# Two top-1 MoE feed-forwards around a gated decaying linear recurrence

A Trainium2 kernel in raw Bass, and a series of changes to it. Each change is traced through the code, then its result is given.

The kernel normalises 2048 token rows in four groups of 512, routes each row to one of eight experts, and adds the half-weighted expert output to `out`; a gated linear recurrence follows, and then a second routed feed-forward. Routing sorts tokens into 23 expert tiles through one-hot and weighted one-hot tables (`lane_oh`, `tile_tok`, `tile_w`) that the tensor engine contracts into row numbers and slot weights. In `ffn`, gpsimd gathers rows into a ring of six slots, the tensor engine transposes and multiplies, the scalar engine applies the ReLU, the vector engine copies expert weights and finishes the tiles, and gpsimd scatters them back with an add. The sync queue moves the inputs, the normalised rows and the residual stream. Every dependency between engines is ordered by an explicit semaphore, many of them with one copy for each of the two feed-forward passes, and the vector engine orders most of its own dependent steps through `order`.

## The inputs

The reference program's inputs, by name, type and shape:

~~~text
L0_attn_x: float32 [4, 512, 128]
L0_attn_Wq: float32 [128, 128]
L0_attn_Wv: float32 [128, 128]
L0_attn_Wo: float32 [128, 128]
L0_attn_Wg: float32 [128, 128]
L0_attn_beta: float32 [16]
L0_attn_ln_gamma: float32 [128]
L0_attn_ln_beta: float32 [128]
L0_ffn_w_router: float32 [128, 8]
L0_ffn_w1: float32 [8, 128, 512]
L0_ffn_b1: float32 [8, 512]
L0_ffn_w2: float32 [8, 512, 128]
L0_ffn_b2: float32 [8, 128]
~~~

## The kernel

This version passes the check below.

~~~python
from contextlib import ExitStack
import concourse.bass as bass
from concourse import mybir
ALU = mybir.AluOpType
ACT = mybir.ActivationFunctionType
AX_X = mybir.AxisListType.X
F32 = mybir.dt.float32
F16 = mybir.dt.float16
I32 = mybir.dt.int32
P = 128
H = 128
T = 2048
NT = T // P
SEQ = 512
NG = T // SEQ
TG = SEQ // P
E = 8
F = 512
FC = F // P
NJ = NT + E - 1
RING = 6
W1C = F + FC
EPS = 1e-5
W_SCALE = 4096.0
ROUND = 1.5 * 2.0 ** 23
C_ID, C_TRI, C_ONE, C_CENTER, C_IOTA, C_DEC, C_MASK, C_TOK = 0, 128, 256, 384, 512, 640, 648, 776
C_LANE = C_TOK + NT
C_ROUND = C_LANE + 1
C_SHARE = C_ROUND + 1 + E
C_END = C_SHARE + P
A_Q, A_V, A_G, A_O, A_GAMMA, A_BETA, A_DECAY, A_ROUTER = 0, 128, 256, 384, 512, 513, 514, 515
A_END = A_ROUTER + E
def program(nc, x, w1, w2, b2, attn, const, out):
    with ExitStack() as ctx:
        def sb(name, shape, dt=F32):
            return ctx.enter_context(nc.sbuf_tensor(name, shape, dt))
        def bank(name):
            return ctx.enter_context(nc.psum_tensor(name, [P, 512], F32))
        def sem(name):
            return ctx.enter_context(nc.semaphore(name))
        def sems(name, n):
            return [sem(f"{name}{i}") for i in range(n)]
        xn_dram = nc.dram_tensor("xn_rows", [T + P, H], F32, kind="Internal").ap()
        xn_rows = xn_dram[0:T, :].rearrange("(t p) h -> p t h", p=P)
        x_rows = x.rearrange("(t p) h -> p t h", p=P)
        out_rows = out.rearrange("(t p) h -> p t h", p=P)
        X = sb("X", [P, NT, H])
        XN = sb("XN", [P, NT, H])
        XT = sb("XT", [P, NG, SEQ])
        W1 = sb("W1", [P, E, W1C])
        W2 = sb("W2", [P, E, FC * H])
        B2 = sb("B2", [P, E, H])
        AW = sb("AW", [P, A_END])
        CST = sb("CST", [P, C_END])
        ident = CST[:, C_ID:C_ID + P]
        bns = sb("bns", [P, TG, 6])
        mv = sb("mv", [P, NT, 2])
        vare = sb("vare", [P, NT])
        rstd = sb("rstd", [P, NT])
        neg_half = sb("neg_half", [P, TG])
        nmr = sb("nmr", [P, NT])
        nmean = sb("nmean", [P, NT])
        router = sb("router", [P, E])
        logits = sb("logits", [P, NT, E])
        rmax = sb("rmax", [P, NT])
        z = sb("z", [P, NT, E])
        ez = sb("ez", [P, NT, E])
        ssum = sb("ssum", [P, NT])
        prob = sb("prob", [P, NT])
        half_w = sb("half_w", [P, NT])
        w_rest = sb("w_rest", [P, NT])
        w_parts = sb("w_parts", [P, NT, 3], F16)
        tile_w = sb("tile_w", [P, NT, 3, NJ], F16)
        w_sum = sb("w_sum", [P, NJ])
        w_of_slot = sb("w_of_slot", [P, NJ])
        key = sb("key", [P, NT, E])
        kmax = sb("kmax", [P, NT])
        oh = sb("oh", [P, E, NT])
        cnt = sb("cnt", [P, E])
        run = sb("run", [P, E, NT])
        part = sb("part", [P, 2 * E, NT])
        tiles = sb("tiles", [P, 1 + E])
        ends = sb("ends", [P, 1 + E])
        base = sb("base", [P, E])
        slot = sb("slot", [P, NT])
        slot_i = sb("slot_i", [P, NT], I32)
        lane_i = sb("lane_i", [P, NT], I32)
        tile_i = sb("tile_i", [P, NT], I32)
        lane_oh = sb("lane_oh", [P, NT, P], F16)
        tile_oh = sb("tile_oh", [P, NT, NJ], F16)
        tile_tok = sb("tile_tok", [P, NT, NJ], F16)
        unused = sb("unused", [P, NJ])
        row_of_slot = sb("row_of_slot", [P, NJ], I32)
        past = sb("past", [P, NJ, E])
        exp_f = sb("exp_f", [P, NJ])
        expert_of_tile = sb("expert_of_tile", [P, NJ], I32)
        xg = sb("xg", [P, RING, H])
        xgt = sb("xgt", [P, RING, P])
        w1c = sb("w1c", [P, RING, W1C])
        hid = sb("hid", [P, 2, F])
        yb = sb("yb", [P, 2, H])
        ys = sb("ys", [P, RING, H])
        decay_t = sb("decay_t", [P, 1])
        decay = sb("decay", [P, 1])
        decay_row = sb("decay_row", [P, SEQ])
        gb_half = sb("gb_half", [P, 2])
        state = sb("state", [P, 2, SEQ])
        yq = sb("yq", [P, 2, SEQ])
        th = sb("th", [P, 2, SEQ])
        gate2 = sb("gate2", [P, 2, SEQ])
        sq = sb("sq", [P, 2, SEQ])
        dg = sb("dg", [P, 2, SEQ])
        bg = sb("bg", [P, 2, SEQ])
        vary = sb("vary", [P, 2, TG])
        rstd_y = sb("rstd_y", [P, 2, TG])
        psT = [bank("psT0"), bank("psT1")]
        psH = [bank("psH0"), bank("psH1")]
        psY = [bank("psY0"), bank("psY1")]
        psR = bank("psR")
        psX = bank("psX")
        psV, psQ, psG, psD = psH[0], psH[1], psY[0], psY[1]
        def logit_bank(k, g):
            return (psH + psY)[g] if k == 0 else psT[g % 2]
        x_in = sems("x_in", NG)
        w1_in, w2_in, b2_in, aw_in, cst_in = sem("w1_in"), sem("w2_in"), sem("b2_in"), sem("aw_in"), sem("cst_in")
        order = sem("order")
        nh_set = sem("nh_set")
        var_sb, rstd_sb, xn_sb = sems("var_sb", 3), sems("rstd_sb", 3), sems("xn_sb", 3)
        xt_ps, xt_sb = sems("xt_ps", 3), sems("xt_sb", 3)
        logit_ps, z_sb, ez_sb, cnt_sb = sems("logit_ps", 2), sems("z_sb", 2), sems("ez_sb", 2), sems("cnt_sb", 2)
        pref_ps, hot_sb, row_ps, row_sb = sems("pref_ps", 2), sems("hot_sb", 2), sems("row_ps", 2), sems("row_sb", 2)
        exp_sb, xn_out = sems("exp_sb", 2), sems("xn_out", 2)
        logit_sb = sems("logit_sb", 2)
        pow_sb, spare_out, rw_ps, rw_sb = sem("pow_sb"), sem("spare_out"), sem("rw_ps"), sem("rw_sb")
        xg_in = [sems(f"xg_in{k}_", RING) for k in range(2)]
        y_out = [sems(f"y_out{k}_", RING) for k in range(2)]
        stream_out = sems("stream_out", 2)
        x_back = sems("x_back", NG)
        oht_sb, tok_sb = sems("oht_sb", 2), sems("tok_sb", 2)
        w_hot, w_ps, b_sb = sems("w_hot", 2), sems("w_ps", 2), sems("b_sb", 2)
        xg_ps, xg_sb, w1_sb, h_ps = sems("xg_ps", 2), sems("xg_sb", 2), sems("w1_sb", 2), sems("h_ps", 2)
        h_sb, y_ps, y_sb = sems("h_sb", 2), sems("y_ps", 2), sems("y_sb", 2)
        dt_sb, decay_sb = sem("dt_sb"), sem("decay_sb")
        v_ps, q_ps, g_ps, scan_sb, yq_sb = sem("v_ps"), sem("q_ps"), sem("g_ps"), sem("scan_sb"), sem("yq_sb")
        d_ps, th_sb, gate_sb, sq_sb, dg_sb, bg_sb = (sem("d_ps"), sem("th_sb"), sem("gate_sb"), sem("sq_sb"),
                                                     sem("dg_sb"), sem("bg_sb"))
        vy_ps, o_ps, vy_sb, ry_sb, x2_sb = sem("vy_ps"), sem("o_ps"), sem("vy_sb"), sem("ry_sb"), sem("x2_sb")
        def place(q, r):
            return q + r // RING, r % RING
        def ring_total(r):
            return 16 * len(range(r, NJ, RING))
        block = ctx.enter_context(nc.Block())
        @block.sync
        def _(sp):
            for g in range(NG):
                sp.dma_start(X[:, g * TG:(g + 1) * TG, :], x_rows[:, g * TG:(g + 1) * TG, :]).then_inc(x_in[g], 16)
                if g == 0:
                    sp.dma_start(CST[:, :], const).then_inc(cst_in, 16)
                    sp.dma_start(AW[:, :], attn).then_inc(aw_in, 16)
            sp.dma_start(W1[:, :, :].rearrange("p e n -> p (e n)"), w1).then_inc(w1_in, 16)
            sp.wait_ge(cst_in, 16)
            sp.dma_start(xn_dram[T:T + P, :], ident).then_inc(spare_out, 16)
            def store_xn(k, g):
                sp.wait_ge(xn_sb[2 * k], g + 1)
                sp.dma_start(xn_rows[:, g * TG:(g + 1) * TG, :],
                             XN[:, g * TG:(g + 1) * TG, :]).then_inc(xn_out[k], 16)
            def store_stream(k, g):
                sp.dma_start(out_rows[:, g * TG:(g + 1) * TG, :],
                             X[:, g * TG:(g + 1) * TG, :]).then_inc(stream_out[k], 16)
            for g in range(NG):
                store_xn(0, g)
            sp.dma_start(W2[:, :, :].rearrange("p e n -> p (e n)"), w2).then_inc(w2_in, 16)
            sp.dma_start(B2[:, :, :].rearrange("p e n -> p (e n)"), b2.partition_broadcast(P)).then_inc(b2_in, 16)
            for g in range(NG):
                store_stream(0, g)
            for r in range(RING):
                sp.wait_ge(y_out[0][r], ring_total(r))
            for g in range(NG):
                sp.dma_start(X[:, g * TG:(g + 1) * TG, :], out_rows[:, g * TG:(g + 1) * TG, :]).then_inc(x_back[g], 16)
            for g in range(NG):
                sp.wait_ge(x2_sb, g + 1)
                store_stream(1, g)
                store_xn(1, g)
            for r in range(RING):
                sp.wait_ge(y_out[1][r], ring_total(r))
        @block.gpsimd
        def _(pool):
            nc.gpsimd.memset(neg_half[:, :], -0.5).then_inc(nh_set, 1)
            pool.wait_ge(nh_set, 1)
            def rsqrt_x(n, g):
                c = slice(g * TG, (g + 1) * TG)
                pool.wait_ge(var_sb[n], g + 1)
                nc.gpsimd.tensor_tensor(rstd[:, c], vare[:, c], neg_half[:, :], ALU.pow).then_inc(pow_sb, 1)
                pool.wait_ge(pow_sb, n * NG + g + 1)
                nc.gpsimd.tensor_tensor(nmr[:, c], nmean[:, c], rstd[:, c], ALU.mult).then_inc(rstd_sb[n], 1)
            def rsqrt_y(b):
                pool.wait_ge(vy_sb, b + 1)
                nc.gpsimd.tensor_tensor(rstd_y[:, b % 2, :], vary[:, b % 2, :], neg_half[:, :],
                                        ALU.pow).then_inc(ry_sb, 1)
            def tile_tokens(k):
                pool.wait_ge(oht_sb[k], 1)
                nc.gpsimd.tensor_tensor(tile_tok[:, :, :], tile_oh[:, :, :],
                                        CST[:, C_TOK:C_TOK + NT].unsqueeze(2).broadcast_to([P, NT, NJ]),
                                        ALU.mult).then_inc(tok_sb[k], 1)
            def ffn(k):
                tile_tokens(k)
                pool.wait_ge(row_sb[k], 1)
                pool.wait_ge(xn_out[k], 16 * NG)
                def gather(j):
                    if j >= RING:
                        pool.wait_ge(xg_ps[k], j - RING + 1)
                    pool.indirect_dma_start(out=xg[:, j % RING, :], out_offset=None, in_=xn_dram,
                                            in_offset=bass.IndirectOffsetOnAxis(ap=row_of_slot[:, j:j + 1], axis=0)
                                            ).then_inc(xg_in[k][j % RING], 16)
                for j in range(RING):
                    gather(j)
                for j in range(NJ):
                    pool.wait_ge(y_sb[k], j + 1)
                    if j == 0:
                        pool.wait_ge(stream_out[k], 16 * NG)
                    pool.indirect_dma_start(out=out, in_=ys[:, j % RING, :], in_offset=None,
                                            out_offset=bass.IndirectOffsetOnAxis(ap=row_of_slot[:, j:j + 1], axis=0),
                                            bounds_check=T - 1, oob_is_err=False, compute_op=ALU.add
                                            ).then_inc(y_out[k][j % RING], 16)
                    if j + RING < NJ:
                        gather(j + RING)
            for g in range(NG):
                rsqrt_x(0, g)
            pool.wait_ge(spare_out, 16)
            ffn(0)
            for g in range(NG):
                rsqrt_x(1, g)
            for b in range(NG):
                rsqrt_y(b)
                rsqrt_x(2, b)
            ffn(1)
        @block.scalar
        def _(act):
            def evacuate(n, g):
                act.wait_ge(xt_ps[n], g + 1)
                nc.scalar.copy(XT[:, g, :], psT[g % 2][:, :]).then_inc(xt_sb[n], 1)
            def softmax_exp(k):
                act.wait_ge(z_sb[k], 1)
                nc.scalar.activation(ez[:, :, :], z[:, :, :], ACT.Exp).then_inc(ez_sb[k], 1)
            def normalise(n, g):
                act.wait_ge(rstd_sb[n], g + 1)
                for t in range(g * TG, (g + 1) * TG):
                    last = nc.scalar.activation(XN[:, t, :], X[:, t, :], ACT.Identity, scale=rstd[:, t:t + 1],
                                                bias=nmr[:, t:t + 1])
                last.then_inc(xn_sb[n], 1)
            def hidden(k, j, r):
                u = r % 2
                act.wait_ge(h_ps[k], j + 1)
                act.wait_ge(w1_sb[k], j + 1)
                for c in range(FC):
                    nc.scalar.activation(hid[:, u, c * P:(c + 1) * P], psH[u][:, c * P:(c + 1) * P], ACT.Relu,
                                         bias=w1c[:, r, F + c:F + c + 1]).then_inc(h_sb[k], 1)
            def ffn(k):
                with act.Fori(0, NJ // RING) as q:
                    for r in range(RING):
                        hidden(k, q * RING + r, r)
                for j in range(NJ - NJ % RING, NJ):
                    hidden(k, j, j % RING)
            def tanh_gate(b):
                act.wait_ge(g_ps, b + 1)
                nc.scalar.activation(th[:, b % 2, :], psG[:, :], ACT.Tanh, scale=0.5).then_inc(th_sb, 1)
            def square(b):
                act.wait_ge(d_ps, b + 1)
                nc.scalar.activation(sq[:, b % 2, :], psD[:, :], ACT.Square).then_inc(sq_sb, 1)
            def beta_gate(b):
                act.wait_ge(gate_sb, b + 1)
                nc.scalar.activation(bg[:, b % 2, :], gate2[:, b % 2, :], ACT.Copy,
                                     scale=gb_half[:, 1:2]).then_inc(bg_sb, 1)
            act.wait_ge(aw_in, 16)
            nc.scalar.activation(decay_t[:, :], AW[:, A_DECAY:A_DECAY + 1], ACT.Tanh, scale=0.5).then_inc(dt_sb, 1)
            for g in range(NG):
                evacuate(0, g)
                if g:
                    normalise(0, g - 1)
            normalise(0, NG - 1)
            softmax_exp(0)
            ffn(0)
            act.wait_ge(decay_sb, 1)
            normalise(1, 0)
            evacuate(1, 0)
            normalise(1, 1)
            evacuate(1, 1)
            tanh_gate(0)
            normalise(1, 2)
            square(0)
            beta_gate(0)
            tanh_gate(1)
            evacuate(1, 2)
            normalise(1, 3)
            for b in range(NG):
                if b + 1 < NG:
                    square(b + 1)
                    beta_gate(b + 1)
                if b + 2 < NG:
                    tanh_gate(b + 2)
                evacuate(2, b)
                if b + 3 < NG:
                    evacuate(1, b + 3)
                normalise(2, b)
            softmax_exp(1)
            ffn(1)
        @block.tensor
        def _(pe):
            def transpose_x(n, g, bank_read=None):
                pe.wait_ge(*((x_in[g], 16), (xn_sb[1], g + 1), (x2_sb, g + 1))[n])
                source = XN if n == 1 else X
                if bank_read:
                    pe.wait_ge(*bank_read)
                for i in range(TG):
                    last = nc.tensor.transpose(psT[g % 2][:, i * P:(i + 1) * P], source[:, g * TG + i, :], ident)
                last.then_inc(xt_ps[n], 1)
            def route(k, g):
                pe.wait_ge(xt_sb[2 * k], g + 1)
                for i in range(TG):
                    last = nc.tensor.matmul(logit_bank(k, g)[:, i * E:(i + 1) * E], XT[:, g, i * P:(i + 1) * P],
                                            router[:, :], start=True, stop=True)
                last.then_inc(logit_ps[k], 1)
            def slot_table(k):
                pe.wait_ge(cnt_sb[k], 1)
                nc.tensor.matmul(psX[:, 0:E], CST[:, C_TRI:C_TRI + P], cnt[:, :], start=True, stop=True)
                nc.tensor.matmul(psX[:, E:2 * E], CST[:, C_SHARE:C_SHARE + P], cnt[:, :],
                                 start=True, stop=True).then_inc(pref_ps[k], 1)
                pe.wait_ge(hot_sb[k], 1)
                pe.wait_ge(tok_sb[k], 1)
                for t in range(NT):
                    last = nc.tensor.matmul(psX[:, 2 * E:2 * E + NJ], lane_oh[:, t, :], tile_tok[:, t, :],
                                            start=(t == 0), stop=(t == NT - 1))
                last.then_inc(row_ps[k], 1)
            def slot_weights(k):
                pe.wait_ge(w_hot[k], 1)
                for t in range(NT):
                    last = nc.tensor.matmul(psR[:, 0:3 * NJ], lane_oh[:, t, :],
                                            tile_w[:, t, :, :].rearrange("p a j -> p (a j)"),
                                            start=(t == 0), stop=(t == NT - 1))
                last.then_inc(w_ps[k], 1)
            def turn(k, q, r):
                q, r = place(q, r)
                pe.wait_ge(xg_in[k][r], q * 16 + 16)
                nc.tensor.transpose(psT[r % 2][:, 0:P], xg[:, r, :], ident).then_inc(xg_ps[k], 1)
            def up(k, q, r):
                q, r = place(q, r)
                j, u = q * RING + r, r % 2
                pe.wait_ge(w1_sb[k], j + 1)
                pe.wait_ge(xg_sb[k], j + 1)
                for c in range(FC):
                    last = nc.tensor.matmul(psH[u][:, c * P:(c + 1) * P], w1c[:, r, c * P:(c + 1) * P],
                                            xgt[:, r, :], start=True, stop=True)
                last.then_inc(h_ps[k], 1)
            def down(k, q, r):
                j, u = q * RING + r, r % 2
                if not isinstance(j, int) or j >= 2:
                    pe.wait_ge(b_sb[k], j - 1)
                e = pe.value_load(expert_of_tile[0:1, bass.ds(j, 1)], min_val=0, max_val=E - 1)
                for c in range(FC):
                    pe.wait_ge(h_sb[k], j * FC + (c + 1))
                    last = nc.tensor.matmul(psY[u][:, 0:H], hid[:, u, c * P:(c + 1) * P],
                                            W2[:, bass.ds(e, 1), c * H:(c + 1) * H].rearrange("p e n -> p (e n)"),
                                            start=(c == 0), stop=(c == FC - 1))
                last.then_inc(y_ps[k], 1)
            def ffn(k):
                pe.wait_ge(exp_sb[k], 1)
                turn(k, 0, 0)
                turn(k, 0, 1)
                slot_weights(k)
                up(k, 0, 0)
                def steady(q, r):
                    turn(k, q, r + 2)
                    up(k, q, r + 1)
                    down(k, q, r)
                rounds = (NJ - 2) // RING
                for r in range(RING):
                    steady(0, r)
                with pe.Fori(1, rounds) as q:
                    for r in range(RING):
                        steady(q, r)
                for r in range(NJ - 2 - rounds * RING):
                    steady(rounds, r)
                q, r = divmod(NJ - 2, RING)
                up(k, q, r + 1)
                down(k, q, r)
                down(k, *place(q, r + 1))
            def project(b):
                pe.wait_ge(xt_sb[1], b + 1)
                for bank_, col, sem_, free in ((psV, A_V, v_ps, scan_sb), (psQ, A_Q, q_ps, yq_sb),
                                               (psG, A_G, g_ps, gate_sb)):
                    if b:
                        pe.wait_ge(free, b)
                    nc.tensor.matmul(bank_[:, :], AW[:, col:col + H], XT[:, b, :],
                                     start=True, stop=True).then_inc(sem_, 1)
            def centre(b):
                pe.wait_ge(yq_sb, b + 1)
                if b:
                    pe.wait_ge(dg_sb, b)
                nc.tensor.matmul(psD[:, :], CST[:, C_CENTER:C_CENTER + P], yq[:, b % 2, :],
                                 start=True, stop=True).then_inc(d_ps, 1)
            def project_out(b):
                pe.wait_ge(sq_sb, b + 1)
                pe.wait_ge(xt_sb[1], min(b + 3, NG))
                if b >= 2:
                    pe.wait_ge(logit_sb[1], b - 1)
                for i in range(TG):
                    last = nc.tensor.matmul(psT[b % 2][:, i:i + 1], sq[:, b % 2, i * P:(i + 1) * P],
                                            CST[:, C_ONE:C_ONE + 1], start=True, stop=True)
                last.then_inc(vy_ps, 1)
                if b:
                    pe.wait_ge(x2_sb, b)
                pe.wait_ge(dg_sb, b + 1)
                for i in range(TG):
                    nc.tensor.matmul(psR[:, i * P:(i + 1) * P], dg[:, b % 2, i * P:(i + 1) * P],
                                     AW[:, A_O:A_O + H], start=True, stop=True)
                pe.wait_ge(bg_sb, b + 1)
                for i in range(TG):
                    last = nc.tensor.matmul(psX[:, i * P:(i + 1) * P], bg[:, b % 2, i * P:(i + 1) * P],
                                            AW[:, A_O:A_O + H], start=True, stop=True)
                last.then_inc(o_ps, 1)
            pe.wait_ge(cst_in, 16)
            pe.wait_ge(aw_in, 16)
            nc.tensor.matmul(psX[:, 0:E], CST[:, C_CENTER:C_CENTER + P], AW[:, A_ROUTER:A_ROUTER + E],
                             start=True, stop=True).then_inc(rw_ps, 1)
            transpose_x(0, 0)
            transpose_x(0, 1)
            pe.wait_ge(rw_sb, 1)
            for g in range(NG):
                route(0, g)
                if g + 2 < NG:
                    transpose_x(0, g + 2, (xt_sb[0], g + 1))
            slot_table(0)
            pe.wait_ge(w2_in, 16)
            ffn(0)
            transpose_x(1, 0)
            project(0)
            transpose_x(1, 1)
            centre(0)
            project(1)
            transpose_x(1, 2, (xt_sb[1], 1))
            for b in range(NG):
                project_out(b)
                if b + 1 < NG:
                    centre(b + 1)
                if b + 2 < NG:
                    project(b + 2)
                transpose_x(2, b, (vy_sb, b + 1))
                if b + 3 < NG:
                    transpose_x(1, b + 3, (xt_sb[1], b + 2))
                route(1, b)
            slot_table(1)
            ffn(1)
        @block.vector
        def _(dve):
            steps = [0]
            def mark(ins):
                steps[0] += 1
                ins.then_inc(order, 1)
                return steps[0]
            def step(ins):
                dve.wait_ge(order, mark(ins))
            def over(ap, n):
                return ap.unsqueeze(2).broadcast_to([ap.shape[0], ap.shape[1], n])
            def rows(ap, n):
                return ap.unsqueeze(1).broadcast_to([ap.shape[0], n, ap.shape[1]])
            v = nc.vector
            def ln_stats(n, g):
                for i in range(TG):
                    last = v.bn_stats(bns[:, i, :], X[:, g * TG + i, :])
                step(last)
                for i in range(TG):
                    last = v.bn_aggr(mv[:, g * TG + i, :], bns[:, i, :])
                step(last)
                v.tensor_scalar(nmean[:, g * TG:(g + 1) * TG], mv[:, g * TG:(g + 1) * TG, 0], -1.0, None, ALU.mult)
                v.tensor_scalar(vare[:, g * TG:(g + 1) * TG], mv[:, g * TG:(g + 1) * TG, 1], EPS, None,
                                ALU.add).then_inc(var_sb[n], 1)
            def keep_logits(k, g):
                dve.wait_ge(logit_ps[k], g + 1)
                dve.wait_ge(rstd_sb[2 * k], g + 1)
                c = slice(g * TG, (g + 1) * TG)
                v.tensor_tensor(logits[:, c, :], logit_bank(k, g)[:, 0:TG * E].rearrange("p (t e) -> p t e", e=E),
                                over(rstd[:, c], E), ALU.mult).then_inc(logit_sb[k], 1)
            def routing(k):
                dve.wait_ge(logit_sb[k], NG)
                step(v.tensor_reduce(rmax[:, :], logits[:, :, :], AX_X, ALU.max))
                v.tensor_tensor(z[:, :, :], logits[:, :, :], over(rmax[:, :], E), ALU.subtract).then_inc(z_sb[k], 1)
                dve.wait_ge(z_sb[k], 1)
                step(v.scalar_tensor_tensor(key[:, :, :], z[:, :, :], 0.0, rows(CST[:, C_DEC:C_DEC + E], NT),
                                            ALU.is_equal, ALU.mult))
                step(v.tensor_reduce(kmax[:, :], key[:, :, :], AX_X, ALU.max))
                step(v.tensor_tensor(oh[:, :, :].rearrange("p e t -> p t e"), key[:, :, :], over(kmax[:, :], E),
                                     ALU.is_equal))
                v.tensor_reduce(cnt[:, :], oh[:, :, :], AX_X, ALU.add).then_inc(cnt_sb[k], 1)
                counted = mark(v.tensor_tensor_scan(run[:, :, :].rearrange("p e t -> p (e t)"),
                                                    CST[:, C_MASK:C_MASK + NT * E],
                                                    oh[:, :, :].rearrange("p e t -> p (e t)"), 0.0, ALU.mult, ALU.add))
                dve.wait_ge(ez_sb[k], 1)
                summed = mark(v.tensor_reduce(ssum[:, :], ez[:, :, :], AX_X, ALU.add))
                dve.wait_ge(order, counted)
                v.tensor_tensor(part[:, 0:E, :], run[:, :, :], oh[:, :, :], ALU.mult)
                dve.wait_ge(order, summed)
                inverted = mark(v.reciprocal(prob[:, :], ssum[:, :]))
                dve.wait_ge(pref_ps[k], 1)
                rounded = mark(v.tensor_scalar(tiles[:, 1:1 + E], psX[:, E:2 * E], 0.5 - 0.5 / P, ROUND, ALU.add, ALU.add))
                dve.wait_ge(order, inverted)
                weighted = mark(v.tensor_scalar(half_w[:, :], prob[:, :], 0.5 * W_SCALE, None, ALU.mult))
                dve.wait_ge(order, rounded)
                added = mark(v.tensor_tensor_scan(ends[:, :], CST[:, C_ROUND:C_ROUND + 1 + E], tiles[:, :], 0.0,
                                                  ALU.add, ALU.add))
                dve.wait_ge(order, weighted)
                first = mark(v.tensor_copy(w_parts[:, :, 0], half_w[:, :]))
                dve.wait_ge(order, added)
                based = mark(v.scalar_tensor_tensor(base[:, :], ends[:, 0:E], float(P), psX[:, 0:E], ALU.mult, ALU.add))
                dve.wait_ge(order, first)
                rest = mark(v.tensor_tensor(w_rest[:, :], half_w[:, :], w_parts[:, :, 0], ALU.subtract))
                dve.wait_ge(order, based)
                placed = mark(v.tensor_tensor(part[:, E:2 * E, :], oh[:, :, :], over(base[:, :], NT), ALU.mult))
                dve.wait_ge(order, rest)
                second = mark(v.tensor_copy(w_parts[:, :, 1], w_rest[:, :]))
                dve.wait_ge(order, placed)
                slotted = mark(v.tensor_reduce(slot[:, :], part[:, :, :].rearrange("p e t -> p t e"), AX_X, ALU.add))
                dve.wait_ge(order, second)
                v.tensor_tensor(w_parts[:, :, 2], w_rest[:, :], w_parts[:, :, 1], ALU.subtract)
                dve.wait_ge(order, slotted)
                step(v.tensor_scalar(slot_i[:, :], slot[:, :], -1.0, None, ALU.add))
                v.tensor_scalar(tile_i[:, :], slot_i[:, :], 7, None, ALU.logical_shift_right)
                step(v.tensor_scalar(lane_i[:, :], slot_i[:, :], P - 1, None, ALU.bitwise_and))
                v.tensor_tensor(tile_oh[:, :, :], rows(CST[:, C_IOTA:C_IOTA + NJ], NT), over(tile_i[:, :], NJ),
                                ALU.is_equal).then_inc(oht_sb[k], 1)
                v.tensor_tensor(lane_oh[:, :, :], rows(CST[:, C_IOTA:C_IOTA + P], NT), over(lane_i[:, :], P),
                                ALU.is_equal).then_inc(hot_sb[k], 1)
                step(v.tensor_tensor(past[:, :, :], rows(ends[:, 1:1 + E], NJ), over(CST[:, C_IOTA:C_IOTA + NJ], E),
                                     ALU.is_le))
                step(v.tensor_reduce(exp_f[:, :], past[:, :, :], AX_X, ALU.add))
                v.tensor_scalar(expert_of_tile[:, :], exp_f[:, :], float(E - 1), None, ALU.min).then_inc(exp_sb[k], 1)
                dve.wait_ge(row_ps[k], 1)
                step(v.tensor_scalar(unused[:, :], psX[:, 2 * E:2 * E + NJ], 0.0, CST[:, C_LANE:C_LANE + 1],
                                     ALU.is_equal, ALU.mult))
                v.scalar_tensor_tensor(row_of_slot[:, :], psX[:, 2 * E:2 * E + NJ], float(T), unused[:, :],
                                       ALU.add, ALU.add).then_inc(row_sb[k], 1)
            def expert(j):
                return dve.value_load(expert_of_tile[0:1, bass.ds(j, 1)], min_val=0, max_val=E - 1)
            def fetch_w1(k, q, r):
                q, r = place(q, r)
                e = expert(q * RING + r)
                v.tensor_copy(w1c[:, r, :], W1[:, bass.ds(e, 1), :].rearrange("p e n -> p (e n)")
                              ).then_inc(w1_sb[k], 1)
            def fetch_x(k, q, r):
                q, r = place(q, r)
                dve.wait_ge(xg_ps[k], q * RING + (r + 1))
                v.tensor_copy(xgt[:, r, :], psT[r % 2][:, 0:P]).then_inc(xg_sb[k], 1)
            def finish(k, q, r):
                e = expert(q * RING + r)
                if not isinstance(q, int) or q:
                    dve.wait_ge(y_out[k][r], q * 16)
                dve.wait_ge(y_ps[k], q * RING + (r + 1))
                v.tensor_tensor(yb[:, r % 2, :], psY[r % 2][:, 0:H],
                                B2[:, bass.ds(e, 1), :].rearrange("p e n -> p (e n)"), ALU.add).then_inc(b_sb[k], 1)
                dve.wait_ge(b_sb[k], q * RING + (r + 1))
                weight = w_of_slot[:, bass.ds(q * RING + r, 1)]
                v.tensor_tensor(ys[:, r, :], yb[:, r % 2, :], weight.broadcast_to([P, H]), ALU.mult).then_inc(y_sb[k], 1)
            def ffn(k):
                dve.wait_ge(exp_sb[k], 1)
                for r in range(3):
                    fetch_w1(k, 0, r)
                dve.wait_ge(oht_sb[k], 1)
                for a in range(3):
                    last = v.tensor_tensor(tile_w[:, :, a, :], tile_oh[:, :, :], over(w_parts[:, :, a], NJ), ALU.mult)
                last.then_inc(w_hot[k], 1)
                fetch_x(k, 0, 0)
                fetch_x(k, 0, 1)
                dve.wait_ge(w_ps[k], 1)
                step(v.tensor_reduce(w_sum[:, :], psR[:, 0:3 * NJ].rearrange("p (a j) -> p j a", a=3), AX_X, ALU.add))
                step(v.tensor_scalar(w_of_slot[:, :], w_sum[:, :], 1.0 / W_SCALE, None, ALU.mult))
                def steady(q, r):
                    fetch_x(k, q, r + 2)
                    s = q * RING + r
                    if not isinstance(s, int) or s > RING - 3:
                        dve.wait_ge(h_ps[k], s - (RING - 4))
                        dve.wait_ge(h_sb[k], FC * s - FC * (RING - 4))
                    fetch_w1(k, q, r + 3)
                    finish(k, q, r)
                rounds = (NJ - 3) // RING
                for r in range(RING):
                    steady(0, r)
                with dve.Fori(1, rounds) as q:
                    for r in range(RING):
                        steady(q, r)
                for r in range(NJ - 3 - rounds * RING):
                    steady(rounds, r)
                for s in range(NJ - 3, NJ):
                    if s + 2 < NJ:
                        fetch_x(k, *divmod(s + 2, RING))
                    finish(k, *divmod(s, RING))
            def stream_stats(b):
                dve.wait_ge(x_back[b], 16)
                ln_stats(1, b)
            def attend(b):
                u = b % 2
                dve.wait_ge(v_ps, b + 1)
                v.tensor_tensor_scan(state[:, u, :], decay_row[:, :], psV[:, :], 0.0,
                                     ALU.mult, ALU.add).then_inc(scan_sb, 1)
                dve.wait_ge(scan_sb, b + 1)
                dve.wait_ge(q_ps, b + 1)
                v.tensor_tensor(yq[:, u, :], psQ[:, :], state[:, u, :], ALU.mult).then_inc(yq_sb, 1)
                dve.wait_ge(th_sb, b + 1)
                v.scalar_tensor_tensor(gate2[:, u, :], th[:, u, :], 1.0, psG[:, :], ALU.add,
                                       ALU.mult).then_inc(gate_sb, 1)
            def gate(b):
                u = b % 2
                dve.wait_ge(gate_sb, b + 1)
                dve.wait_ge(d_ps, b + 1)
                dve.wait_ge(sq_sb, b + 1)
                v.scalar_tensor_tensor(dg[:, u, :], psD[:, :], gb_half[:, 0:1], gate2[:, u, :], ALU.mult,
                                       ALU.mult).then_inc(dg_sb, 1)
            def var_y(b):
                dve.wait_ge(vy_ps, b + 1)
                v.tensor_scalar(vary[:, b % 2, :], psT[b % 2][:, 0:TG], 1.0 / H, EPS, ALU.mult,
                                ALU.add).then_inc(vy_sb, 1)
            def add_attention(b):
                dve.wait_ge(o_ps, b + 1)
                dve.wait_ge(ry_sb, b + 1)
                for i in range(TG):
                    t = b * TG + i
                    last = v.scalar_tensor_tensor(X[:, t, :], psR[:, i * P:(i + 1) * P], rstd_y[:, b % 2, i:i + 1],
                                                  X[:, t, :], ALU.mult, ALU.add)
                step(last)
                chunk = X[:, b * TG:(b + 1) * TG, :].rearrange("p t h -> p (t h)")
                v.tensor_tensor(chunk, chunk, psX[:, :], ALU.add).then_inc(x2_sb, 1)
                dve.wait_ge(x2_sb, b + 1)
                ln_stats(2, b)
            v.memset(tiles[:, 0:1], ROUND)
            for g in range(NG):
                dve.wait_ge(x_in[g], 16)
                ln_stats(0, g)
                if g == 0:
                    dve.wait_ge(rw_ps, 1)
                    v.tensor_copy(router[:, :], psX[:, 0:E]).then_inc(rw_sb, 1)
            dve.wait_ge(cst_in, 16)
            for g in range(NG):
                keep_logits(0, g)
            routing(0)
            dve.wait_ge(w1_in, 16)
            dve.wait_ge(b2_in, 16)
            ffn(0)
            dve.wait_ge(dt_sb, 1)
            v.tensor_scalar(decay[:, :], decay_t[:, :], 0.5, 0.5, ALU.mult, ALU.add)
            v.memset(decay_row[:, :], 1.0)
            step(v.tensor_scalar(gb_half[:, :], AW[:, A_GAMMA:A_GAMMA + 2], 0.5, None, ALU.mult))
            v.tensor_scalar(decay_row[:, :], decay_row[:, :], decay[:, 0:1], None, ALU.mult).then_inc(decay_sb, 1)
            stream_stats(0)
            stream_stats(1)
            attend(0)
            stream_stats(2)
            gate(0)
            stream_stats(3)
            for b in range(NG):
                var_y(b)
                if b + 1 < NG:
                    attend(b + 1)
                add_attention(b)
                if b:
                    keep_logits(1, b - 1)
                if b + 1 < NG:
                    gate(b + 1)
            keep_logits(1, NG - 1)
            routing(1)
            ffn(1)
def kernel(**inputs):
    import numpy as np
    import concourse.bacc as bacc
    from concourse.bass_utils import run_bass_kernel_spmd
    a = {n: np.asarray(v) for n, v in inputs.items()}
    w1 = a["L0_ffn_w1"].transpose(1, 0, 2)
    b1 = a["L0_ffn_b1"].reshape(E, FC, P).transpose(2, 0, 1)
    w2 = a["L0_ffn_w2"].reshape(E, FC, P, H).transpose(2, 0, 1, 3)
    attn = np.concatenate([a["L0_attn_Wq"].T, a["L0_attn_Wv"].T, a["L0_attn_Wg"].T, a["L0_attn_Wo"].T,
                           a["L0_attn_ln_gamma"][:, None], a["L0_attn_ln_beta"][:, None],
                           np.repeat(a["L0_attn_beta"], H // a["L0_attn_beta"].shape[0])[:, None],
                           a["L0_ffn_w_router"]], axis=1)
    const = np.zeros((P, C_END), np.float32)
    const[:, C_ID:C_ID + P] = np.eye(P)
    const[:, C_TRI:C_TRI + P] = np.triu(np.ones((P, P)), 1)
    const[:, C_ONE:C_ONE + P] = 1.0
    const[:, C_CENTER:C_CENTER + P] = np.eye(P) - 1.0 / H
    const[:, C_IOTA:C_IOTA + P] = np.arange(P)
    const[:, C_DEC:C_DEC + E] = E - np.arange(E)
    const[:, C_MASK:C_MASK + NT * E] = np.tile(np.arange(NT) > 0, E)
    const[:, C_TOK:C_TOK + NT] = np.arange(P)[:, None] + P * np.arange(NT) - T
    const[:, C_LANE] = np.arange(P)
    const[:, C_ROUND:C_ROUND + 1 + E] = -ROUND
    const[:, C_SHARE:C_SHARE + P] = 1.0 / P
    arrays = {
        "x": np.ascontiguousarray(a["L0_attn_x"].reshape(T, H)),
        "w1": np.ascontiguousarray(np.concatenate([w1, b1], axis=2).reshape(P, E * W1C)),
        "w2": np.ascontiguousarray(w2.reshape(P, E * F)),
        "b2": np.ascontiguousarray(a["L0_ffn_b2"].reshape(E * H)),
        "attn": np.ascontiguousarray(attn),
        "const": const,
    }
    nc = bacc.Bacc("TRN2", target_bir_lowering=False, num_devices=1)
    args = [nc.dram_tensor(n, v.shape, mybir.dt.from_np(v.dtype), kind="ExternalInput").ap()
            for n, v in arrays.items()]
    out = nc.dram_tensor("out", (T, H), F32, kind="ExternalOutput").ap()
    program(nc, *args, out)
    r = run_bass_kernel_spmd(nc, [arrays], core_ids=[0])
    return r.results[0]["out"].reshape(a["L0_attn_x"].shape)
~~~

## The check

Each version is built for the chip and then run in the instruction-level simulator with its race detector on. The run must end, and the outputs must be finite and agree with the reference within bounds. A version can fail by a data race (a PSUM bank conflict among them), a semaphore race, a deadlock, NaN or inf, wrong values, a read of memory that it has not written, or a refusal by the build. The simulator fills memory that was never written with NaN and refuses most reads of bytes that still belong to an earlier tile.

## Change 1, to the kernel above

~~~diff
--- before.py
+++ after.py
@@ -21,6 +21,7 @@
 RING = 6
 W1C = F + FC
 EPS = 1e-5
+WARM = [0, 0, 0, 0, 0, 0, 0]
 W_SCALE = 4096.0
 ROUND = 1.5 * 2.0 ** 23
 C_ID, C_TRI, C_ONE, C_CENTER, C_IOTA, C_DEC, C_MASK, C_TOK = 0, 128, 256, 384, 512, 640, 648, 776
@@ -86,6 +87,7 @@
         slot_i = sb("slot_i", [P, NT], I32)
         lane_i = sb("lane_i", [P, NT], I32)
         tile_i = sb("tile_i", [P, NT], I32)
+        idle = sb("idle", [P, 512], F16)
         lane_oh = sb("lane_oh", [P, NT, P], F16)
         tile_oh = sb("tile_oh", [P, NT, NJ], F16)
         tile_tok = sb("tile_tok", [P, NT, NJ], F16)
@@ -124,7 +126,7 @@
         x_in = sems("x_in", NG)
         w1_in, w2_in, b2_in, aw_in, cst_in = sem("w1_in"), sem("w2_in"), sem("b2_in"), sem("aw_in"), sem("cst_in")
         order = sem("order")
-        nh_set = sem("nh_set")
+        nh_set, idle_sb = sem("nh_set"), sem("idle_sb")
         var_sb, rstd_sb, xn_sb = sems("var_sb", 3), sems("rstd_sb", 3), sems("xn_sb", 3)
         xt_ps, xt_sb = sems("xt_ps", 3), sems("xt_sb", 3)
         logit_ps, z_sb, ez_sb, cnt_sb = sems("logit_ps", 2), sems("z_sb", 2), sems("ez_sb", 2), sems("cnt_sb", 2)
@@ -202,6 +204,10 @@
                 nc.gpsimd.tensor_tensor(tile_tok[:, :, :], tile_oh[:, :, :],
                                         CST[:, C_TOK:C_TOK + NT].unsqueeze(2).broadcast_to([P, NT, NJ]),
                                         ALU.mult).then_inc(tok_sb[k], 1)
+                for a in range(3):
+                    last = nc.gpsimd.tensor_tensor(tile_w[:, :, a, :], tile_oh[:, :, :],
+                                                   w_parts[:, :, a].unsqueeze(2).broadcast_to([P, NT, NJ]), ALU.mult)
+                last.then_inc(w_hot[k], 1)
             def ffn(k):
                 tile_tokens(k)
                 pool.wait_ge(row_sb[k], 1)
@@ -306,6 +312,9 @@
             ffn(1)
         @block.tensor
         def _(pe):
+            def keep_warm(n, bank_):
+                for _ in range(n):
+                    nc.tensor.matmul(bank_[:, :], idle[:, 0:P], idle[:, :], start=True, stop=True)
             def transpose_x(n, g, bank_read=None):
                 pe.wait_ge(*((x_in[g], 16), (xn_sb[1], g + 1), (x2_sb, g + 1))[n])
                 source = XN if n == 1 else X
@@ -321,10 +330,12 @@
                                             router[:, :], start=True, stop=True)
                 last.then_inc(logit_ps[k], 1)
             def slot_table(k):
+                keep_warm(WARM[5], psX)
                 pe.wait_ge(cnt_sb[k], 1)
                 nc.tensor.matmul(psX[:, 0:E], CST[:, C_TRI:C_TRI + P], cnt[:, :], start=True, stop=True)
                 nc.tensor.matmul(psX[:, E:2 * E], CST[:, C_SHARE:C_SHARE + P], cnt[:, :],
                                  start=True, stop=True).then_inc(pref_ps[k], 1)
+                keep_warm(WARM[6], psR)
                 pe.wait_ge(hot_sb[k], 1)
                 pe.wait_ge(tok_sb[k], 1)
                 for t in range(NT):
@@ -363,14 +374,18 @@
                                             start=(c == 0), stop=(c == FC - 1))
                 last.then_inc(y_ps[k], 1)
             def ffn(k):
+                slot_weights(k)
+                if k == 0:
+                    keep_warm(WARM[1], psR)
                 pe.wait_ge(exp_sb[k], 1)
                 turn(k, 0, 0)
                 turn(k, 0, 1)
-                slot_weights(k)
                 up(k, 0, 0)
                 def steady(q, r):
                     turn(k, q, r + 2)
                     up(k, q, r + 1)
+                    if k == 0 and isinstance(q, int) and q + r == 0:
+                        pe.wait_ge(w2_in, 16)
                     down(k, q, r)
                 rounds = (NJ - 2) // RING
                 for r in range(RING):
@@ -430,9 +445,11 @@
                 if g + 2 < NG:
                     transpose_x(0, g + 2, (xt_sb[0], g + 1))
             slot_table(0)
-            pe.wait_ge(w2_in, 16)
             ffn(0)
+            pe.wait_ge(x_back[0], 16)
+            keep_warm(WARM[2], psR)
             transpose_x(1, 0)
+            keep_warm(WARM[3], psR)
             project(0)
             transpose_x(1, 1)
             centre(0)
@@ -553,6 +570,8 @@
                 e = expert(q * RING + r)
                 if not isinstance(q, int) or q:
                     dve.wait_ge(y_out[k][r], q * 16)
+                elif k + r == 0:
+                    dve.wait_ge(b2_in, 16)
                 dve.wait_ge(y_ps[k], q * RING + (r + 1))
                 v.tensor_tensor(yb[:, r % 2, :], psY[r % 2][:, 0:H],
                                 B2[:, bass.ds(e, 1), :].rearrange("p e n -> p (e n)"), ALU.add).then_inc(b_sb[k], 1)
@@ -563,15 +582,11 @@
                 dve.wait_ge(exp_sb[k], 1)
                 for r in range(3):
                     fetch_w1(k, 0, r)
-                dve.wait_ge(oht_sb[k], 1)
-                for a in range(3):
-                    last = v.tensor_tensor(tile_w[:, :, a, :], tile_oh[:, :, :], over(w_parts[:, :, a], NJ), ALU.mult)
-                last.then_inc(w_hot[k], 1)
-                fetch_x(k, 0, 0)
-                fetch_x(k, 0, 1)
                 dve.wait_ge(w_ps[k], 1)
                 step(v.tensor_reduce(w_sum[:, :], psR[:, 0:3 * NJ].rearrange("p (a j) -> p j a", a=3), AX_X, ALU.add))
                 step(v.tensor_scalar(w_of_slot[:, :], w_sum[:, :], 1.0 / W_SCALE, None, ALU.mult))
+                fetch_x(k, 0, 0)
+                fetch_x(k, 0, 1)
                 def steady(q, r):
                     fetch_x(k, q, r + 2)
                     s = q * RING + r
@@ -629,6 +644,7 @@
                 v.tensor_tensor(chunk, chunk, psX[:, :], ALU.add).then_inc(x2_sb, 1)
                 dve.wait_ge(x2_sb, b + 1)
                 ln_stats(2, b)
+            v.memset(idle[:, :], 0.0).then_inc(idle_sb, 1)
             v.memset(tiles[:, 0:1], ROUND)
             for g in range(NG):
                 dve.wait_ge(x_in[g], 16)
@@ -641,7 +657,6 @@
                 keep_logits(0, g)
             routing(0)
             dve.wait_ge(w1_in, 16)
-            dve.wait_ge(b2_in, 16)
             ffn(0)
             dve.wait_ge(dt_sb, 1)
             v.tensor_scalar(decay[:, :], decay_t[:, :], 0.5, 0.5, ALU.mult, ALU.add)
~~~

The change builds `tile_w` on gpsimd instead of the vector engine, moves `slot_weights`, the `fetch_x` calls and the `w2_in` and `b2_in` waits, and adds `idle` with zero-count `keep_warm` calls. Two things are to be checked: whether `oht_sb[k]` orders every write of `w_parts` before gpsimd reads it, and whether the moved waits still precede the first reads of `W2` and `B2`.

`w_parts[:, :, 0]` and `w_parts[:, :, 1]` are written by marked copies, which `dve.wait_ge(order, first)` and `dve.wait_ge(order, second)` wait out. The write of `w_parts[:, :, 2]` carries no increment. Behind it on the same queue come `slot_i`, `tile_i` and `lane_i`, two of them under `step`, and then the `tile_oh` instruction that raises `oht_sb[k]`. Two of these three are waited out, on a queue that runs in order, so the write ahead of them has finished too. `tile_tokens` starts with `pool.wait_ge(oht_sb[k], 1)`, so gpsimd reads finished parts.

`W2` is read only in `down`. The first call, in `steady(0, 0)` with `k == 0`, has `q + r == 0`, so `pe.wait_ge(w2_in, 16)` stands directly before it. `B2` is read only in `finish`; `finish(0, 0, 0)` has `q` equal to 0, takes `elif k + r == 0` and waits for `b2_in`. Sixteen is each DMA's full count.

The moved `slot_weights(k)` needs `w_hot[k]`, raised before any gather, so `w_ps[k]` arrives before `fetch_x` needs a transpose. gpsimd's second-pass writes of `tile_w` wait for `oht_sb[1]`, which the vector engine raises after its wait for `w_ps[0]`. The new `pe.wait_ge(x_back[0], 16)` waits for a read-back that needs no tensor work after `ffn(0)`. Zero-count `keep_warm` calls issue nothing.

Verdict: it passes the check.

Result: the version passed the check.

## Change 2, on top of change 1

~~~diff
--- before.py
+++ after.py
@@ -422,6 +422,7 @@
                     last = nc.tensor.matmul(psT[b % 2][:, i:i + 1], sq[:, b % 2, i * P:(i + 1) * P],
                                             CST[:, C_ONE:C_ONE + 1], start=True, stop=True)
                 last.then_inc(vy_ps, 1)
+                keep_warm(WARM[4], psT[1 - b % 2]) if False else None
                 if b:
                     pe.wait_ge(x2_sb, b)
                 pe.wait_ge(dg_sb, b + 1)
@@ -433,6 +434,8 @@
                     last = nc.tensor.matmul(psX[:, i * P:(i + 1) * P], bg[:, b % 2, i * P:(i + 1) * P],
                                             AW[:, A_O:A_O + H], start=True, stop=True)
                 last.then_inc(o_ps, 1)
+            pe.wait_ge(idle_sb, 1)
+            keep_warm(WARM[0], psR)
             pe.wait_ge(cst_in, 16)
             pe.wait_ge(aw_in, 16)
             nc.tensor.matmul(psX[:, 0:E], CST[:, C_CENTER:C_CENTER + P], AW[:, A_ROUTER:A_ROUTER + E],
@@ -582,11 +585,15 @@
                 dve.wait_ge(exp_sb[k], 1)
                 for r in range(3):
                     fetch_w1(k, 0, r)
+                dve.wait_ge(oht_sb[k], 1)
+                for a in range(3):
+                    last = v.tensor_tensor(tile_w[:, :, a, :], tile_oh[:, :, :], over(w_parts[:, :, a], NJ), ALU.mult)
+                last.then_inc(w_hot[k], 1)
+                fetch_x(k, 0, 0)
+                fetch_x(k, 0, 1)
                 dve.wait_ge(w_ps[k], 1)
                 step(v.tensor_reduce(w_sum[:, :], psR[:, 0:3 * NJ].rearrange("p (a j) -> p j a", a=3), AX_X, ALU.add))
                 step(v.tensor_scalar(w_of_slot[:, :], w_sum[:, :], 1.0 / W_SCALE, None, ALU.mult))
-                fetch_x(k, 0, 0)
-                fetch_x(k, 0, 1)
                 def steady(q, r):
                     fetch_x(k, q, r + 2)
                     s = q * RING + r
~~~

The change adds a vector-engine build of `tile_w` that increments `w_hot[k]`, puts the first `fetch_x` calls before the `w_ps[k]` wait, and adds an `idle_sb` wait with zero-count `keep_warm` calls. Two things are to be checked: whether every write of `tile_w` is ordered against the others and before `slot_weights` reads, and whether the `fetch_x` waits can be met in `pe`'s order.

In the version it starts from, gpsimd writes `tile_w` in `tile_tokens(0)` and raises `w_hot[0]`; `slot_weights(0)` waits for 1 and reads `tile_w` in 16 matmuls. The vector engine now writes `tile_w` again in `ffn(0)`. Before its first multiply the last tensor-engine progress it has awaited is `dve.wait_ge(row_ps[0], 1)`, printed with `k`, raised by the last matmul of `slot_table(0)`. The matmuls of `slot_weights(0)` come after that one, and `w_ps[0]` is awaited only below the new writes. The write is unordered against those reads.

It is also unordered against gpsimd's writes, since `tok_sb[0]`, behind `row_ps[0]`, covers only `tile_tok`. Before the first vector multiply only gpsimd can have raised `w_hot[0]`, so the reads are the newer access that this write meets. Both builds form the same products, so a chip would store equal bytes; the detector checks order.

`fetch_x(k, 0, 0)` waits for `turn(k, 0, 0)`, which needs gathered rows but nothing below it on the vector queue, so those waits can be met. The race on `tile_w` ends the check.

Verdict: it fails with a data race.

Result: the version failed with a data race.

~~~text
RaceCondition: Single-core race (core 0)
WRITE(tile_w) without proper synchronization with prior op READ(tile_w) which is PE instruction #52, but this WRITE is only synchronized with PE instructions through #51.
Prior Instruction I-902 :  PE Matmult wait:S[w_hot0]>=1 out=[dt.float32@psR_set:[[512, 128], [1, 69]]] in=[dt.float16@tile_w_set:[[1104, 128], [1, 69]], dt.float16@lane_oh_set:[[2048, 128], [1, 128]]] start_tensor_calc=True stop_tensor_calc=False tile_size=(128, 128) tile_position=(0, 0) 
Current Instruction I-3223 : DVE TensorTensor wait:S[oht_sb0]>=1 out=[dt.float16@tile_w_set:[[1104, 128], [69, 16], [1, 23]]] in=[dt.float16@tile_oh_set:[[368, 128], [1, 368]], dt.float16@w_parts_set:[[48, 128], [3, 16], [0, 23]]] op=AluOpType.mult 
~~~

## Change 3, to the kernel above

~~~diff
--- before.py
+++ after.py
@@ -124,7 +124,7 @@
         x_in = sems("x_in", NG)
         w1_in, w2_in, b2_in, aw_in, cst_in = sem("w1_in"), sem("w2_in"), sem("b2_in"), sem("aw_in"), sem("cst_in")
         order = sem("order")
-        nh_set = sem("nh_set")
+        nh_set, idle_sb = sem("nh_set"), sem("idle_sb")
         var_sb, rstd_sb, xn_sb = sems("var_sb", 3), sems("rstd_sb", 3), sems("xn_sb", 3)
         xt_ps, xt_sb = sems("xt_ps", 3), sems("xt_sb", 3)
         logit_ps, z_sb, ez_sb, cnt_sb = sems("logit_ps", 2), sems("z_sb", 2), sems("ez_sb", 2), sems("cnt_sb", 2)
@@ -202,6 +202,10 @@
                 nc.gpsimd.tensor_tensor(tile_tok[:, :, :], tile_oh[:, :, :],
                                         CST[:, C_TOK:C_TOK + NT].unsqueeze(2).broadcast_to([P, NT, NJ]),
                                         ALU.mult).then_inc(tok_sb[k], 1)
+                for a in range(3):
+                    last = nc.gpsimd.tensor_tensor(tile_w[:, :, a, :], tile_oh[:, :, :],
+                                                   w_parts[:, :, a].unsqueeze(2).broadcast_to([P, NT, NJ]), ALU.mult)
+                last.then_inc(w_hot[k], 1)
             def ffn(k):
                 tile_tokens(k)
                 pool.wait_ge(row_sb[k], 1)
~~~

The change adds three gpsimd multiplies to `tile_tokens` that write `tile_w` and increment `w_hot[k]`, and declares the semaphore `idle_sb`. Two things are to be checked: whether all writes of `tile_w` are ordered against one another and before the reads in `slot_weights` by its wait on `w_hot[k]`, and whether `oht_sb[k]` orders every write of `w_parts` before gpsimd reads it.

`ffn(k)` on the vector engine still writes `tile_w` three times, behind `dve.wait_ge(oht_sb[k], 1)`, a semaphore the vector engine raises itself. gpsimd now writes the same bytes in `tile_tokens(k)`, after the instruction that raises `tok_sb[k]`. The vector engine's last news of gpsimd there comes through `row_ps[0]`: `slot_table(0)` waits for `tok_sb[0]`, which covers `tile_tok` and none of the three multiplies behind it. The vector engine never waits for `w_hot[0]`. Its first multiply is therefore a write unordered against gpsimd's first one.

The count breaks too: `w_hot[0]` receives 2 increments while `slot_weights` waits for 1, so its reads can overlap the other writer. Those matmuls stand behind `turn(k, 0, 1)` and two gathers that gpsimd issues after its multiplies; the clash of the writers comes first. Both builds form equal products, so a chip would keep the right bytes; the detector checks order.

For `w_parts`, the first two parts are waited out through `order`, and the last is written ahead of the `tile_oh` instruction raising `oht_sb[k]`, on the same in-order queue, so gpsimd's wait for `oht_sb[k]` covers it. That place holds, but the race on `tile_w` fails the check.

Verdict: it fails with a data race.

Result: the version failed with a data race.

~~~text
RaceCondition: Single-core race (core 0)
WRITE(tile_w) without proper synchronization with prior op WRITE(tile_w) which is Pool instruction #16, but this WRITE is only synchronized with Pool instructions through #15.
Prior Instruction I-130 :  PL TensorTensor out=[dt.float16@tile_w_set:[[1104, 128], [69, 16], [1, 23]]] in=[dt.float16@tile_oh_set:[[368, 128], [1, 368]], dt.float16@w_parts_set:[[48, 128], [3, 16], [0, 23]]] op=AluOpType.mult 
Current Instruction I-3221 : DVE TensorTensor wait:S[oht_sb0]>=1 out=[dt.float16@tile_w_set:[[1104, 128], [69, 16], [1, 23]]] in=[dt.float16@tile_oh_set:[[368, 128], [1, 368]], dt.float16@w_parts_set:[[48, 128], [3, 16], [0, 23]]] op=AluOpType.mult 
~~~
